# Final residual turned to channel layout by VectorE block transposes and a DRAM round trip instead of TensorE, with stores moved into the second phase

A Trainium2 kernel in raw Bass, reviewed for correctness before it was run.

## The reference

~~~python
import numpy as np
import jax
import jax.numpy as jnp
def _softmax(x, axis=-1):
    return jax.nn.softmax(x, axis=axis)
def _gelu(x):
    return jax.nn.gelu(x, approximate=True)
def _silu(x):
    return jax.nn.silu(x)
def _sigmoid(x):
    return jax.nn.sigmoid(x)
def _layernorm(x, axis=-1, eps=1e-05):
    m = jnp.mean(x, axis=axis, keepdims=True)
    v = jnp.var(x, axis=axis, keepdims=True)
    return (x - m) / jnp.sqrt(v + eps)
def _scatter_add(tgt, idx, src, axis=0):
    return tgt.at[idx].add(src)
def _segment_sum(src, seg, n):
    return jax.ops.segment_sum(src, seg, n)
kernel_name = 'mk_conv_attn_hybrid_d2_conv_nchw512_r2_f0da52'
def setup_inputs(seed: int=0):
    np.random.seed(seed)
    _w = jnp.asarray
    def _rec_inputs():
        import jax
        import jax.numpy as jnp
        _gk = jax.random.key(seed)
        x = 7.22e-05 + 1 * jax.random.normal(jax.random.fold_in(_gk, 1), (16, 256, 32, 32), jnp.float32)
        return x
    x = _rec_inputs()
    def _L0_conv_setup():
        import jax, jax.numpy as jnp
        import numpy as np
        GROUPS = 8
        EPS = 1e-05
        def group_norm(x, w, b, groups=GROUPS, eps=EPS):
            B, C, H, W = x.shape
            xg = x.reshape(B, groups, C // groups, H, W)
            mean = xg.mean(axis=(2, 3, 4), keepdims=True)
            var = xg.var(axis=(2, 3, 4), keepdims=True)
            xg = (xg - mean) * jax.lax.rsqrt(var + eps)
            x = xg.reshape(B, C, H, W)
            return x * w[None, :, None, None] + b[None, :, None, None]
        key = jax.random.key(seed)
        ks = jax.random.split(key, 7)
        C = 256
        x = jax.random.normal(ks[0], (16, C, 32, 32), dtype=jnp.float32)
        norm_w = jnp.ones((C,), dtype=jnp.float32)
        norm_b = jnp.zeros((C,), dtype=jnp.float32)
        s = 1.0 / np.sqrt(C)
        qkv_w = jax.random.uniform(ks[1], (3 * C, C), jnp.float32, -s, s)
        qkv_b = jax.random.uniform(ks[2], (3 * C,), jnp.float32, -s, s)
        proj_w = jax.random.uniform(ks[3], (C, C), jnp.float32, -s, s)
        proj_b = jax.random.uniform(ks[4], (C,), jnp.float32, -s, s)
        return {'x': x, 'norm_w': norm_w, 'norm_b': norm_b, 'qkv_w': qkv_w, 'qkv_b': qkv_b, 'proj_w': proj_w, 'proj_b': proj_b}
    _L0_conv_all = _L0_conv_setup()
    _L0_conv_in = {k: v for k, v in _L0_conv_all.items() if k in ('norm_w', 'norm_b', 'qkv_w', 'qkv_b', 'proj_w', 'proj_b')}
    del _L0_conv_all
    def _L1_attn_setup():
        import jax, jax.numpy as jnp
        import numpy as np
        EPS = 1e-12
        key = jax.random.key(seed)
        x = jax.random.normal(key, (8, 1024, 256), dtype=jnp.float32)
        return {'x': x}
    _L1_attn_all = _L1_attn_setup()
    _L1_attn_in = {k: v for k, v in _L1_attn_all.items() if k in ()}
    del _L1_attn_all
    def _L1_ffn_setup():
        import jax, jax.numpy as jnp
        import numpy as np
        IN_FEATURES = 256
        FEATURES = 256
        BATCH, SEQ = (8, 4096)
        def _ste(x_orig, y_proc):
            return x_orig + jax.lax.stop_gradient(y_proc - x_orig)
        key = jax.random.key(seed)
        kx, kw = jax.random.split(key)
        x = jax.random.normal(kx, (BATCH, SEQ, IN_FEATURES), dtype=jnp.float32)
        weight = jax.random.normal(kw, (IN_FEATURES, FEATURES), dtype=jnp.float32) / np.sqrt(IN_FEATURES)
        bias = jnp.zeros((FEATURES,), dtype=jnp.float32)
        return {'x': x, 'weight': weight, 'bias': bias}
    _L1_ffn_all = _L1_ffn_setup()
    _L1_ffn_in = {k: v for k, v in _L1_ffn_all.items() if k in ('weight', 'bias')}
    del _L1_ffn_all
    return {'x': x, 'L0_conv_norm_w': _L0_conv_in['norm_w'], 'L0_conv_norm_b': _L0_conv_in['norm_b'], 'L0_conv_qkv_w': _L0_conv_in['qkv_w'], 'L0_conv_qkv_b': _L0_conv_in['qkv_b'], 'L0_conv_proj_w': _L0_conv_in['proj_w'], 'L0_conv_proj_b': _L0_conv_in['proj_b'], 'L1_ffn_weight': _L1_ffn_in['weight'], 'L1_ffn_bias': _L1_ffn_in['bias']}
def reference(x, L0_conv_norm_w, L0_conv_norm_b, L0_conv_qkv_w, L0_conv_qkv_b, L0_conv_proj_w, L0_conv_proj_b, L1_ffn_weight, L1_ffn_bias):
    import jax
    import jax.numpy as jnp
    def _L0_conv_ref(x, norm_w, norm_b, qkv_w, qkv_b, proj_w, proj_b):
        import jax, jax.numpy as jnp
        import numpy as np
        GROUPS = 8
        EPS = 1e-05
        def group_norm(x, w, b, groups=GROUPS, eps=EPS):
            B, C, H, W = x.shape
            xg = x.reshape(B, groups, C // groups, H, W)
            mean = xg.mean(axis=(2, 3, 4), keepdims=True)
            var = xg.var(axis=(2, 3, 4), keepdims=True)
            xg = (xg - mean) * jax.lax.rsqrt(var + eps)
            x = xg.reshape(B, C, H, W)
            return x * w[None, :, None, None] + b[None, :, None, None]
        B, C, H, W = x.shape
        h_in = x
        xn = group_norm(x, norm_w, norm_b)
        qkv = jnp.einsum('oc,bchw->bohw', qkv_w, xn) + qkv_b[None, :, None, None]
        q, k, v = jnp.split(qkv, 3, axis=1)
        q = q.reshape(B, C, H * W)
        k = k.reshape(B, C, H * W)
        v = v.reshape(B, C, H * W)
        attn = jnp.einsum('bci,bcj->bij', q, k) / jnp.sqrt(jnp.asarray(C, x.dtype))
        attn = jax.nn.softmax(attn, axis=-1)
        out = jnp.einsum('bij,bcj->bci', attn, v).reshape(B, C, H, W)
        out = jnp.einsum('oc,bchw->bohw', proj_w, out) + proj_b[None, :, None, None]
        return h_in + out
    def _L1_attn_ref(x):
        import jax, jax.numpy as jnp
        import numpy as np
        EPS = 1e-12
        xn = x / (jnp.linalg.norm(x, axis=-1, keepdims=True) + EPS)
        scores = jnp.einsum('bid,bjd->bij', xn, xn)
        scores = scores * scores
        weights = jax.nn.softmax(scores, axis=-1)
        context = jnp.einsum('bij,bjd->bid', weights, x)
        return context
    def _L1_ffn_ref(x, weight, bias):
        import jax, jax.numpy as jnp
        import numpy as np
        IN_FEATURES = 256
        FEATURES = 256
        BATCH, SEQ = (8, 4096)
        def _ste(x_orig, y_proc):
            return x_orig + jax.lax.stop_gradient(y_proc - x_orig)
        weight_centered = weight - jnp.mean(weight)
        weight_bin = jnp.sign(weight_centered)
        weight_bin_ste = _ste(weight, weight_bin)
        scale_gamma = jnp.mean(jnp.abs(weight))
        effective_weight = weight_bin_ste * scale_gamma
        y = jnp.dot(x, effective_weight) + bias
        act_clipped = jnp.clip(y, -1.0, 1.0)
        quant_dequant = jnp.round(act_clipped * 7.0) / 7.0
        return _ste(y, quant_dequant)
    def _gn(v, G=32, eps=1e-05):
        B_, C_, H_, W_ = v.shape
        g = v.reshape(B_, G, C_ // G, H_, W_)
        m = jnp.mean(g, axis=(2, 3, 4), keepdims=True)
        s = jnp.var(g, axis=(2, 3, 4), keepdims=True)
        return ((g - m) / jnp.sqrt(s + eps)).reshape(v.shape)
    def _ln_c(v, eps=1e-06):
        m = jnp.mean(v, axis=1, keepdims=True)
        s = jnp.var(v, axis=1, keepdims=True)
        return (v - m) / jnp.sqrt(s + eps)
    def _ln_t(v, eps=1e-05):
        m = jnp.mean(v, axis=-1, keepdims=True)
        s = jnp.var(v, axis=-1, keepdims=True)
        return (v - m) / jnp.sqrt(s + eps)
    def _to_tokens(v):
        B_, C_, H_, W_ = v.shape
        return v.reshape(B_, C_, H_ * W_).transpose(0, 2, 1)
    def _from_tokens(t, like):
        B_, C_, H_, W_ = like.shape
        return t.transpose(0, 2, 1).reshape(B_, C_, H_, W_)
    x = _L0_conv_ref(x, L0_conv_norm_w, L0_conv_norm_b, L0_conv_qkv_w, L0_conv_qkv_b, L0_conv_proj_w, L0_conv_proj_b)
    t = _to_tokens(x)
    t = t + _L1_attn_ref(_ln_t(t))
    t = t + _L1_ffn_ref(_ln_t(t), L1_ffn_weight, L1_ffn_bias)
    x = _from_tokens(t, x)
    return x
_drawn_inputs = setup_inputs
def setup_inputs(seed=0):
    import zlib
    import numpy as np
    out = dict(_drawn_inputs(seed))
    spreads = {'L0_conv_norm_w': (1.0, 0.6), 'L0_conv_norm_b': (0.0, 0.1), 'L1_ffn_bias': (0.0, 0.1)}
    factors = {}
    for name, (base, spread) in spreads.items():
        noise = np.random.default_rng([zlib.crc32(name.encode()), seed]).standard_normal(out[name].shape)
        drawn = base * np.exp(spread * noise) if base else spread * noise
        out[name] = jnp.asarray(drawn.astype(out[name].dtype))
    for name, factor in factors.items():
        out[name] = (out[name] * factor).astype(out[name].dtype)
    return out
~~~

## The kernel before

This version passed the check below.

Parts that the change does not touch are left out, as marked.

~~~python
import math
from contextlib import ExitStack
import concourse.bass as bass
from concourse import mybir
F32 = mybir.dt.float32
F32R = mybir.dt.float32r
ALU = mybir.AluOpType
ACT = mybir.ActivationFunctionType
AX = mybir.AxisListType
P = 128
BANK = 512
Q = 32
GROUPS = 8
GN_EPS = 1e-5
LN_EPS = 1e-5
NORM_EPS = 1e-12
LEVELS = 7.0
ROUND = 1.5 * 2.0 ** 23
def build(nc, x, norm_w, norm_b, qkv_w, qkv_b, proj_w, proj_b, ffn_w, ffn_b, out):
    B, C, H, W = x.shape
    N = H * W
    KC = C // P
    NT = N // P
    HALF = N // 2
    HT = NT // 2
    ROOT_C = math.sqrt(C)
    DEEP = 4
    PARTS = [(J, 0, (J + 1) * P) for J in range(NT - 1)] + [(NT - 1, 0, HALF), (NT - 1, HALF, N)]
    NP = len(PARTS)
    SQ = P // Q
# ... lines 31 to 33 left out
    SENT = NT - 1
    SENT_OF = [(SENT + 1) // 2, SENT // 2]
    GROUP_OF = [g for g, (n0, n1) in enumerate(GROUPS1) for _ in range(n0, n1)]
# ... lines 37 to 44 left out
    with ExitStack() as ctx:
        def sb(name, shape, dt=F32):
            return ctx.enter_context(nc.sbuf_tensor(name, shape, dt))
        def ps(name, shape):
            return ctx.enter_context(nc.psum_tensor(name, shape, F32))
        def sem(name):
            return ctx.enter_context(nc.semaphore(name))
        ident = sb("ident", [P, P])
        group_mean = sb("group_mean", [P, P])
        ones = sb("ones", [P, P])
        powers = sb("powers", [P, 2, HT])
        minus_half = powers[:, 0, :]
        minus_one = sb("minus_one", [P, HT])
        eps_or_none = sb("eps_or_none", [P, 2, HT])
        ln_eps = eps_or_none[:, 0, :]
        norm_eps = sb("norm_eps", [P, HT])
        qk_hi = sb("qk_hi", [P, KC, C], F32R)
        qk_lo = sb("qk_lo", [P, KC, C], F32R)
# ... lines 63 to 78 left out
        x_tok = sb("x_tok", [P, NT, C])
        tok = sb("tok", [P, NT, C])
        ln_x = sb("ln_x", [P, DEEP, C])
        cos_x = sb("cos_x", [P, DEEP, C])
        val = sb("val", [P, NT, 2 * C + 2], F32R)
        tokT_hi = sb("tokT_hi", [P, KC, N], F32R)
        tokT_lo = sb("tokT_lo", [P, KC, N], F32R)
        ln2 = sb("ln2", [P, NT, C])
        expo = sb("expo", [P, DEEP, N])
        y_sb = sb("y_sb", [P, 2, KC, HALF])
        prob = sb("prob", [P, 2, NT, N], F32R)
        a_hi = prob[:, 0, 0:KC, :]
        a_lo = prob[:, 0, KC:2 * KC, :]
        v = prob[:, 0, 2 * KC:2 * KC + NT // 2, :].rearrange("p a (t c) -> p (a t) c", t=2)
        eT_slots = [prob[:, 1, 2 * i:2 * i + 2, :] for i in (2, 3, 0)]
        eT_hi = [eT_slots[n % 3][:, 0] for n in range(SENT)] + [prob[:, 1, 2, :]]
        eT_lo = [eT_slots[n % 3][:, 1] for n in range(SENT)] + [prob[:, 1, 3, :]]
        e_turned = x_norm
        e_back = sb("e_back", [P, 2, SQ, NT * Q])
        x_quad = e_back[:, :, :, :].rearrange("p s i f -> p (s i) f")
        e_scratch = nc.dram_tensor("e_scratch", (NT, P, N), F32).ap()
        e2_scratch = nc.dram_tensor("e2_scratch", (len(E2G), P, (NT - 1) * P), F32).ap()
        ln2_scratch = nc.dram_tensor("ln2_scratch", (2, P, N), F32).ap()
        ln2_in = ln2_scratch.rearrange("h (q c) (b f) -> h b c q f", q=SQ, b=SQ)
        ln2_back = [expo[:, 2], expo[:, 3]]
        e2_flat = x_tok[:, :, :].rearrange("p n c -> p (n c)")
        e_in = e_scratch.rearrange("n (i j) (q f) -> n q j i f", i=SQ, q=SQ)
        gn_stats = sb("gn_stats", [P, KC, 2, 6])
        gn_mv = sb("gn_mv", [P, KC, 2])
        gn_m = sb("gn_m", [P, KC])
        gn_d = sb("gn_d", [P, KC])
        gn_e = sb("gn_e", [P, KC])
        gn_v = sb("gn_v", [P, KC])
        gn_r = sb("gn_r", [P, KC])
        gn_a = sb("gn_a", [P, KC])
        gn_ma = sb("gn_ma", [P, KC])
        gn_b = sb("gn_b", [P, KC])
        neg_max = sb("neg_max", [P, NT])
        row_sum1 = sb("row_sum1", [P, NT])
        inv_sum1 = sb("inv_sum1", [P, NT])
        ln_stats = sb("ln_stats", [P, NT, 6])
# ... lines 120 to 136 left out
        inv_sum2 = sb("inv_sum2", [P, NT])
        qkv_ld = tok[:, :, :].rearrange("p t c -> p (t c)")[:, 0:3 * KC * C].rearrange("p (t c) -> p t c", c=C)
        proj_ld = ln2[:, 0:KC, :]
        ffn_ld = ln2[:, KC:2 * KC, :]
        above = ln2[:, 2 * KC:3 * KC, :]
        below = ln2[:, 3 * KC:4 * KC, :]
        projT = expo[:, 0, 0:KC * C].rearrange("p (t c) -> p t c", c=C)
        bv_wide = expo[:, 1, 0:KC * P].rearrange("p (t c) -> p t c", c=P)
# ... lines 145 to 222 left out
        t2_steps = sem("t2_steps")
        t2_made = sem("t2_made")
        ln2_stats_made = sem("ln2_stats_made")
        ln2_mv_made = sem("ln2_mv_made")
        ln2_pool = sem("ln2_pool")
        ln2_scale = sem("ln2_scale")
        ln2_made = sem("ln2_made")
        ln2_turned = sem("ln2_turned")
        ln2_written = [sem("ln2_written0"), sem("ln2_written1")]
        ln2_landed = [sem("ln2_landed0"), sem("ln2_landed1")]
        ln2T_up = sem("ln2T_up")
        ln2T_hi_made = sem("ln2T_hi_made")
        ln2T_made = sem("ln2T_made")
        y_up = sem("y_up")
        y_made = sem("y_made")
        clip_made = sem("clip_made")
        q_steps = sem("q_steps")
        q_made = sem("q_made")
        tT_up = sem("tT_up")
        out_made = sem("out_made")
        last_steps = sem("last_steps")
        last_out = sem("last_out")
        stored = [sem("stored0"), sem("stored1")]
        NORM_LOADS, FFN_LOADS = 16 * 2, 16 * 3
        block = ctx.enter_context(nc.Block())
        y_turn = [turn[:, m * HALF:(m + 1) * HALF] for m in range(KC)]
        y_wide = [wide[0][:, m * HALF:(m + 1) * HALF] for m in range(KC)]
        PLACES = dict(y=[y_turn, y_turn], tT=[turn, turn])
        LAST = dict(ln2T=[wide[1], turn], y=[y_wide, [narrow[0][:, :], narrow[1][:, :]]], tT=[wide[1], wide[0]])
        def tile(t):
            return slice(t * P, (t + 1) * P)
        def by_tile(a):
            return a.rearrange("p (n q t) -> p q n t", q=SQ, t=Q)
        def by_quad(a):
            return a.rearrange("p (q n t) -> p q n t", q=SQ, t=Q)
        def offset(J):
# ... lines 259 to 273 left out
        def _(sp):
            def load_x(b):
                for k in range(KC):
                    sp.dma_start(x_raw[:, k], x_d[b, :, k]).then_inc(x_loaded[k], 16)
            def store(f, hf):
                sp.wait_ge(out_made, 2 * f + hf + 1)
                for k in range(KC):
                    sp.dma_start(out_quad_d[f, k, :, :, hf * P:(hf + 1) * P],
                                 y_sb[:, hf, k].rearrange("p (q f) -> p q f", q=SQ)).then_inc(stored[hf], 16)
            def store_last(hf, k):
                sp.wait_ge(last_out, KC * hf + k + 1)
                sp.dma_start(out_quad_d[B - 1, k, :, :, hf * P:(hf + 1) * P],
                             y_sb[:, hf, k].rearrange("p (q f) -> p q f", q=SQ)).then_inc(stored[hf], 16)
            def load_quads(b):
                for q in range(SQ):
# ... lines 289 to 312 left out
                sp.wait_ge(e1_written[n % 2], due)
                if n < 2:
                    sp.wait_ge(quad_turned[n], due)
                else:
                    sp.wait_ge(eT_made[n % 2], due)
                for q in range(SQ):
                    sp.dma_start(e_back[q * Q:(q + 1) * Q, n % 2], e_in[n, q]).then_inc(e1_landed[n % 2], 16)
            def send_ln2(f, hf):
                sp.wait_ge(ln2_turned, 2 * f + hf + 1)
                sp.dma_start(ln2_scratch[hf], e_turned[:, hf]).then_inc(ln2_written[hf], 16)
            def fetch_ln2(f, hf):
                sp.wait_ge(ln2_written[hf], 16 * (f + 1))
                back = ln2_back[hf].rearrange("p (q f) -> p q f", q=SQ)
                for c in range(SQ):
                    sp.dma_start(back[c * Q:(c + 1) * Q], ln2_in[hf, c]).then_inc(ln2_landed[hf], 16)
            def send2(b, g):
                sp.wait_ge(e2_turned, (NT - 1) * b + E2G[g][-1])
                sp.dma_start(e2_scratch[g, :, 0:e2_width(g) * P], e2_sent(g)).then_inc(e2_written[e2_slot(g)], 16)
            def fetch2(b, g):
                due = 16 * e2_count(b, g)
                sp.wait_ge(e2_written[e2_slot(g)], due)
                if g >= 2:
                    sp.wait_ge(e2T_made[e2_slot(g)], due)
                source = e2_scratch[g, :, 0:e2_width(g) * P].rearrange("(i t) (q f) -> q t i f", t=Q, q=SQ)
                back = e2_back(g).rearrange("p (i f) -> p i f", i=SQ)
                for q in range(SQ):
                    sp.dma_start(back[q * Q:(q + 1) * Q], source[q]).then_inc(e2_landed[e2_slot(g)], 16)
            def second(b):
                send2(b, 0)
                fetch2(b, 0)
                send2(b, 1)
                send2(b, 2)
                fetch2(b, 1)
                send2(b, 3)
                fetch2(b, 2)
                send2(b, 4)
                fetch2(b, 3)
                fetch2(b, 4)
            def front(b, f):
                if f is not None:
                    for hf in range(2):
                        send_ln2(f, hf)
                        fetch_ln2(f, hf)
                for n in range(SENT):
                    send(b, n)
                    fetch(b, n)
                if f is not None:
                    store(f, 0)
                    store(f, 1)
            reload(1)
            front(0, None)
            reload_quads(1)
            second(0)
            with sp.Fori(1, B - 1) as b:
                reload(b + 1)
                front(b, b - 1)
                reload_quads(b + 1)
                second(b)
            front(B - 1, B - 2)
            second(B - 1)
            for hf in range(2):
                for k in range(KC):
                    store_last(hf, k)
            sp.wait_ge(stored[0], 16 * KC * B)
            sp.wait_ge(stored[1], 16 * KC * B)
        @block.tensor
        def _(pe):
            def three(parts, outs, first=True, last=True):
                for i, (lhsT, rhs) in enumerate(parts):
                    for o, r in zip(outs, rhs):
                        mm = pe.matmul(o, lhsT, r, start=first and i == 0, stop=last and i == len(parts) - 1)
                return mm
            def query_weights(k):
                pe.wait_ge(qkv_loaded, 16)
                for o in range(KC):
                    mm = pe.matmul(wide[0][:, k * C:(k + 1) * C], qkv_ld[:, o, tile(k)], qkv_ld[:, KC + o, :],
                                   start=o == 0, stop=o == KC - 1)
                if k == KC - 1:
                    mm.then_inc(prep_pe, 1)
            def prepare():
                pe.wait_ge(proj_loaded, 16)
                for j in range(KC):
                    for i in range(KC):
                        mm = pe.transpose(turn[:, j * C + i * P:j * C + (i + 1) * P],
                                          proj_ld[:, i, tile(j)], ident[:, :])
                mm.then_inc(prep_pe, 1)
                pe.wait_ge(gn_var, 1)
                pe.wait_ge(qkv_b_loaded, 16)
                for k in range(KC):
                    for o in range(KC):
                        mm = pe.matmul(narrow[1][:, k:k + 1], qkv_ld[:, KC + o, tile(k)], qkv_b_c[:, o:o + 1],
                                       start=o == 0, stop=o == KC - 1)
                mm.then_inc(prep_pe, 1)
                pe.wait_ge(prep_act, 1)
                for k in range(KC):
                    for o in range(KC):
                        mm = pe.matmul(wide[1][:, k * C:(k + 1) * C], qkv_ld[:, 2 * KC + o, tile(k)], projT[:, o, :],
                                       start=o == 0, stop=o == KC - 1)
                mm.then_inc(prep_pe, 1)
# ... lines 412 to 506 left out
            def scores2(b, u):
# ... lines 508 to 523 left out
                three(parts, [wide[J % 2][:, o + s.start:o + s.stop] for s in cuts]).then_inc(s2_up, 1)
            def product2_block(b, n, j, first, last):
                if j < n:
                    g = E2G_OF[n]
                    pe.wait_ge(e2T_made[e2_slot(g)], 16 * (e2_count(b, g) + 1))
                hi, lo = prob[:, 0, j, tile(n)], prob[:, 1, j, tile(n)]
                w = C + 2
                o = out2[n % 4]
                pe.matmul(o[:, 0:w], hi, val[:, j, 0:w], start=j == first, stop=False)
                pe.matmul(o[:, 0:C], hi, val[:, j, w:w + C], start=False, stop=False, skip_group_check=True)
                mm = pe.matmul(o[:, 0:w], lo, val[:, j, 0:w], start=False, stop=j == last)
                if j == last:
                    mm.then_inc(pv2_up, 1)
            def products2_begin(b):
# ... lines 538 to 554 left out
            def product2(b, n):
                if n >= 4:
                    pe.wait_ge(t2_made, NT * b + n - 3)
                elif n == 3:
                    pe.wait_ge(cosT_made, N1 * b + N1)
                if n == HT:
                    pe.wait_ge(p_last_made, 2 * b + 2)
                for j in range(NT):
                    product2_block(b, n, j, 0, 7)
            def turn_ln2(f, hf, places):
                for t in range(HT):
                    pe.wait_ge(ln2_made, NT * f + HT * hf + t + 1)
                    for k in range(KC):
                        mm = pe.transpose(places["ln2T"][hf][:, k * HALF + t * P:k * HALF + (t + 1) * P],
                                          ln2[:, HT * hf + t, tile(k)], ident[:, :])
                mm.then_inc(ln2T_up, 1)
            def ffn(f, hf):
                pe.wait_ge(ln2T_made, 2 * f + hf + 1)
                for m in range(KC):
                    for k in range(KC):
                        for part in (tokT_lo, tokT_hi):
                            mm = pe.matmul(PLACES["y"][hf][m], sign_w[:, k, tile(m)],
                                           part[:, k, hf * HALF:(hf + 1) * HALF],
                                           start=k == 0 and part is tokT_lo, stop=k == KC - 1 and part is tokT_hi)
                mm.then_inc(y_up, 1)
            def ffn_last(f, hf, places):
                for m in range(KC):
                    for k in range(KC):
                        if m == 0:
                            pe.wait_ge(ln2T_made, 2 * f + KC * hf + k + 1)
                        for part in (tokT_lo, tokT_hi):
                            mm = pe.matmul(places["y"][hf][m], sign_w[:, k, tile(m)],
                                           part[:, k, hf * HALF:(hf + 1) * HALF],
                                           start=k == 0 and part is tokT_lo, stop=k == KC - 1 and part is tokT_hi)
                    mm.then_inc(y_up, 1)
            def turn_t(f, hf, places=PLACES):
                for k in range(KC):
                    for t in range(HT):
                        mm = pe.transpose(places["tT"][hf][:, k * HALF + t * P:k * HALF + (t + 1) * P],
                                          tok[:, HT * hf + t, tile(k)], ident[:, :])
                mm.then_inc(tT_up, 1)
            def front(b, f, more):
                if f is not None:
                    pe.wait_ge(sq2_made, NP * f + NP)
                queries(b, 0)
                if f is None:
                    weight_sums()
                queries(b, 1)
                if f is None:
                    pe.wait_ge(prep_dve, 10)
                else:
                    pe.wait_ge(t2_made, NT * f + NT)
                values(b, 0)
                values(b, 1)
                scores1(b, 0)
                scores1(b, 1)
                values(b, 2)
                values(b, 3)
                if f is not None:
                    ffn(f, 0)
                scores1(b, 2)
                scores1(b, 3)
                if more:
                    pe.wait_ge(v_made, 4 * b + 4)
                    group_means(b + 1)
                if f is not None:
                    pe.wait_ge(y_made, 4 * f + 2)
                    ffn(f, 1)
                scores1(b, 4)
                if more:
                    group_vars(b + 1)
                if f is not None:
                    pe.wait_ge(y_made, 4 * f + 4)
                    turn_t(f, 0)
                product1(b, 0)
                scores1(b, 5)
                if f is not None:
                    pe.wait_ge(out_made, 2 * f + 1)
                    turn_t(f, 1)
                if more:
                    pe.wait_ge(gn_var, b + 2)
                product1(b, 1)
                scores1(b, 6)
                product1(b, 2)
                scores1(b, 7)
                product1(b, 3)
                turn_cos(b, 0)
                if f is not None:
                    pe.wait_ge(out_made, 2 * f + 2)
                turn_last_e1(b)
                product1(b, 4)
                scores2(b, 0)
                scores2(b, 1)
                product1(b, 5)
                product1(b, 6)
                turn_cos(b, 1)
                product1(b, 7)
                scores2(b, 2)
                turn_cos(b, 2)
                scores2(b, 3)
                products2_begin(b)
                scores2(b, 4)
                turn_cos(b, 3)
                scores2(b, 5)
                scores2(b, 6)
                scores2(b, 7)
                scores2(b, 8)
            def back(b):
                products2_end(b)
                for n in range(2, NT):
# ... lines 665 to 673 left out
            with pe.Fori(1, B - 1) as b:
                back(b - 1)
                front(b, b - 1, True)
            back(B - 2)
            front(B - 1, B - 2, False)
            f = B - 1
# ... lines 680 to 686 left out
            turn_ln2(f, 1, LAST)
            turn_t(f, 0, LAST)
            pe.wait_ge(y_made, 4 * f + KC)
            turn_t(f, 1, LAST)
            ffn_last(f, 1, LAST)
        @block.scalar
        def _(act):
            def normalise(b, k, again):
                act.wait_ge(gn_scale, b + 1)
                if again:
                    act.wait_ge(e2_written[k], 16 * E2_OF[k] * b)
                act.activation(by_tile(x_norm[:, k]), by_quad(x_raw[:, k]), ACT.Identity, bias=gn_b[:, k:k + 1],
                               scale=gn_a[:, k:k + 1]).then_inc(xn_made, 1)
            def norm_hi(b, k, again):
# ... lines 701 to 786 left out
            def ln2T_hi(f, hf):
                act.wait_ge(ln2_landed[hf], 16 * SQ * (f + 1))
                for k in range(KC):
                    last = act.activation(
                        tokT_hi[:, k, hf * HALF:(hf + 1) * HALF].rearrange("p (n q t) -> p n q t", q=SQ, t=Q),
                        ln2_back[hf].rearrange("p (q k n t) -> p k n q t", q=SQ, k=KC, t=Q)[:, k], ACT.Copy)
                last.then_inc(ln2T_hi_made, 1)
            def ln2T_hi_last(f, hf, places):
                act.wait_ge(ln2T_up, hf + 1)
                for k in range(KC):
                    act.activation(tokT_hi[:, k, hf * HALF:(hf + 1) * HALF],
                                   places["ln2T"][hf][:, k * HALF:(k + 1) * HALF], ACT.Copy).then_inc(ln2T_hi_made, 1)
            def ffn_out(f, hf, reuse):
                act.wait_ge(y_up, 2 * f + hf + 1)
                if reuse:
                    act.wait_ge(stored[hf], 16 * KC * f)
                for m in range(KC):
                    act.activation(by_quad(y_sb[:, hf, m]), by_tile(PLACES["y"][hf][m]), ACT.Identity,
                                   bias=ffn_b_c[:, m:m + 1], scale=w_mean[:, 1:2]).then_inc(y_made, 1)
            def ffn_out_last(f, hf, places):
                act.wait_ge(stored[hf], 16 * KC * f)
                for m in range(KC):
                    act.wait_ge(y_up, 2 * f + KC * hf + m + 1)
                    act.activation(by_quad(y_sb[:, hf, m]), by_tile(places["y"][hf][m]), ACT.Identity,
                                   bias=ffn_b_c[:, m:m + 1], scale=w_mean[:, 1:2]).then_inc(y_made, 1)
            def front(b, f, more, reuse=True):
                if f is not None:
# ... lines 814 to 883 left out
                exp2(b, 8)
            def back(b, more):
                e2T_hi(b, 3)
                e2T_hi(b, 4)
# ... lines 888 to 926 left out
        def _(dve):
# ... lines 928 to 933 left out
            def prepare():
# ... lines 935 to 944 left out
                for o in range(KC):
                    last = dve.tensor_scalar(bv_wide[:, o, :], ones[:, :], qkv_b_c[:, 2 * KC + o:2 * KC + o + 1],
                                             None, ALU.mult)
                last.then_inc(prep_dve, 1)
                first_norm_lo(0)
                dve.wait_ge(prep_pe, 3)
# ... lines 951 to 959 left out
                dve.tensor_tensor(out_bias[:, :], narrow[0][:, 0:C], out_bias[:, :], ALU.add
                                  ).then_inc(prep_dve, 1)
                dve.tensor_reduce(w_sum[:, 0:1], ffn_ld, AX.XY, ALU.add).then_inc(prep_dve, 1)
            def weight_means():
                dve.wait_ge(prep_pe, 6)
# ... lines 965 to 987 left out
            def gn_variance(b):
                dve.wait_ge(gn_var_up, b + 1)
                dve.tensor_scalar(gn_v[:, :], gn_up, GN_EPS, None, ALU.add).then_inc(gn_var, 1)
            def x_tokens(b, g):
                dve.wait_ge(quad_biased, 2 * b + g + 1)
# ... lines 993 to 995 left out
            def query_lo(b, m):
                dve.wait_ge(a_hi_made, 2 * b + m + 1)
                dve.scalar_tensor_tensor(a_lo[:, m], wide[m][:, :], a_bias[:, m:m + 1], a_hi[:, m].bitcast(F32),
                                         ALU.add, ALU.subtract).then_inc(a_made, 1)
            def value_lo(b, p):
                dve.wait_ge(v_hi_made, 4 * b + p + 1)
# ... lines 1002 to 1007 left out
            def e1_turn(b, n, f=None):
# ... lines 1009 to 1013 left out
                dve.transpose(e_turned[:, n % 2].rearrange("p (q n t) -> p n q t", q=SQ, n=NT),
                              expo[:, n % DEEP].rearrange("p (n q t) -> p n q t", q=SQ, n=NT)).then_inc(e1_turned, 1)
            def e1T_lo(b, n):
                dve.wait_ge(eT_hi_made, SENT * b + n + 1)
                dve.tensor_sub(eT_lo[n].rearrange("p (n i t) -> p n i t", n=NT, i=SQ),
# ... lines 1019 to 1024 left out
            def residual1(b, n):
# ... lines 1026 to 1032 left out
                dve.scalar_tensor_tensor(tok[:, n], out1[n][:, 0:C], inv_sum1[:, n:n + 1], x_tok[:, n],
                                         ALU.mult, ALU.add).then_inc(t1_made, 1)
                dve.wait_ge(t1_made, i + 1)
                dve.bn_stats(ln_stats[:, n, :], tok[:, n]).then_inc(ln1_stats_made, 1)
                aside(ln1_stats_made, i + 1)
                dve.bn_aggr(ln_mv[:, n, :], ln_stats[:, n, :]).then_inc(ln1_mv_made, 1)
# ... lines 1039 to 1063 left out
            def e2T_lo(b, J):
                g, m = E2G_OF[J], e2_first(J)
                dve.wait_ge(e2T_hi_made, (NT - 1) * b + J)
                back = e2_back(g).rearrange("p (i n t) -> p n i t", i=SQ, t=Q)[:, m:m + J]
                low = dve.tensor_sub(prob[:, 1, 0:J, tile(J)].rearrange("p n (i t) -> p n i t", i=SQ), back,
                                     prob[:, 0, 0:J, tile(J)].rearrange("p n (i t) -> p n i t", i=SQ).bitcast(F32))
                if J == E2G[g][-1]:
                    low.then_inc(e2T_made[e2_slot(g)], 16)
            def residual2(b, n):
# ... lines 1073 to 1075 left out
                dve.wait_ge(t2_steps, i + 1)
                dve.scalar_tensor_tensor(tok[:, n], out2[n % 4][:, 0:C], inv_sum2[:, n:n + 1], tok[:, n],
                                         ALU.mult, ALU.add).then_inc(t2_made, 1)
                dve.wait_ge(t2_made, i + 1)
                dve.bn_stats(ln2_stats[:, n, :], tok[:, n]).then_inc(ln2_stats_made, 1)
                aside(ln2_stats_made, i + 1)
                dve.bn_aggr(ln2_mv[:, n, :], ln2_stats[:, n, :]).then_inc(ln2_mv_made, 1)
            def ln2_turn(f, hf):
                dve.wait_ge(ln2_made, NT * f + HT * (hf + 1))
                dve.wait_ge(xn_hi_made, KC * f + KC + hf + 1)
                dve.wait_ge(xn_lo_made, KC * f + KC + hf + 1)
                for k in range(KC):
                    last = dve.transpose(
                        e_turned[:, hf].rearrange("p (c k n t) -> p k n c t", c=SQ, k=KC, t=Q)[:, k],
                        ln2[:, HT * hf:HT * (hf + 1), tile(k)].rearrange("p n (c t) -> p n c t", t=Q))
                last.then_inc(ln2_turned, 1)
            def ln2T_lo(f, hf):
                dve.wait_ge(ln2T_hi_made, 2 * f + hf + 1)
                for k in range(KC):
                    hi = tokT_hi[:, k, hf * HALF:(hf + 1) * HALF].rearrange("p (n q t) -> p n q t", q=SQ, t=Q)
                    lo = tokT_lo[:, k, hf * HALF:(hf + 1) * HALF].rearrange("p (n q t) -> p n q t", q=SQ, t=Q)
                    last = dve.tensor_sub(
                        lo, ln2_back[hf].rearrange("p (q k n t) -> p k n q t", q=SQ, k=KC, t=Q)[:, k], hi.bitcast(F32))
                last.then_inc(ln2T_made, 1)
            def ln2T_lo_last(f, hf, places):
                half = slice(hf * HALF, (hf + 1) * HALF)
                for k in range(KC):
                    dve.wait_ge(ln2T_hi_made, 2 * f + KC * hf + k + 1)
                    dve.tensor_sub(tokT_lo[:, k, half], places["ln2T"][hf][:, k * HALF:(k + 1) * HALF],
                                   tokT_hi[:, k, half].bitcast(F32)).then_inc(ln2T_made, 1)
            def clip(f, hf):
                dve.wait_ge(y_made, 4 * f + 2 * hf + 2)
                dve.tensor_scalar(y_sb[:, hf], y_sb[:, hf], 1.0, -1.0, ALU.min, ALU.max).then_inc(clip_made, 1)
            def round_last(f, hf, m):
                y, i = y_sb[:, hf, m], 3 * (KC * hf + m)
                dve.wait_ge(y_made, 4 * f + KC * hf + m + 1)
                dve.tensor_scalar(y, y, 1.0, -1.0, ALU.min, ALU.max).then_inc(last_steps, 1)
                dve.wait_ge(last_steps, i + 1)
                dve.tensor_scalar(y, y, LEVELS, ROUND, ALU.mult, ALU.add).then_inc(last_steps, 1)
                dve.wait_ge(last_steps, i + 2)
                dve.tensor_scalar(y, y, -ROUND, 1.0 / LEVELS, ALU.add, ALU.mult).then_inc(last_steps, 1)
            def output_last(hf, m, places):
                dve.wait_ge(tT_up, 2 * (B - 1) + hf + 1)
                dve.wait_ge(last_steps, 3 * (KC * hf + m + 1))
                y = by_quad(y_sb[:, hf, m])
                dve.tensor_tensor(y, by_tile(places["tT"][hf][:, m * HALF:(m + 1) * HALF]), y, ALU.add
                                  ).then_inc(last_out, 1)
            def output(f, hf):
                dve.wait_ge(tT_up, 2 * f + hf + 1)
                dve.wait_ge(q_made, 2 * f + hf + 1)
                for k in range(KC):
                    y = by_quad(y_sb[:, hf, k])
                    last = dve.tensor_tensor(y, by_tile(PLACES["tT"][hf][:, k * HALF:(k + 1) * HALF]), y, ALU.add)
                last.then_inc(out_made, 1)
            def front(b, f, more):
                if f is None:
                    dve.wait_ge(prep_dve, 8)
                    dve.transpose(quad_bias[:, :, :], out_bias[:, :].rearrange("p (cb cc) -> p cb cc", cc=Q)
                                  ).then_inc(quad_bias_made, 1)
                    weight_means()
                if more:
                    gn_sums(b + 1, 0)
                query_lo(b, 0)
                if f is not None:
                    ln2_turn(f, 1)
                query_lo(b, 1)
                value_lo(b, 0)
                value_lo(b, 1)
                if f is None:
                    dve.wait_ge(prep_act, 2)
                x_tokens(b, 0)
                row_max(b, 0)
                if f is not None:
                    ln2T_lo(f, 0)
                e1_turn(b, 0, f)
# ... lines 1151 to 1153 left out
                value_lo(b, 2)
                value_lo(b, 3)
                if more:
                    gn_sums(b + 1, 1)
                if f is not None:
                    ln2T_lo(f, 1)
                row_max(b, 2)
                if f is not None:
                    clip(f, 0)
                e1_turn(b, 2)
                row_max(b, 3)
                if more:
                    gn_deviation(b + 1)
                e1T_lo(b, 0)
                e1_turn(b, 3)
                if f is not None:
                    clip(f, 1)
                row_max(b, 4)
                if more:
                    gn_variance(b + 1)
                if f is not None:
                    output(f, 0)
                e1_turn(b, 4)
                e1T_lo(b, 1)
                residual1(b, 0)
                row_max(b, 5)
                e1T_lo(b, 2)
                e1_turn(b, 5)
                residual1(b, 1)
                row_max(b, 6)
                e1T_lo(b, 3)
                e1_turn(b, 6)
                if f is not None:
                    output(f, 1)
                row_max(b, 7)
                e1T_lo(b, 4)
                cosT_lo(b, 0)
                e1T_lo(b, 5)
                residual1(b, 2)
                residual1(b, 3)
                e1T_last_lo(b)
                e1T_lo(b, 6)
                residual1(b, 4)
                residual1(b, 5)
                e2_hi(b, 0)
                e2_hi(b, 1)
                residual1(b, 6)
                cosT_lo(b, 1)
                residual1(b, 7)
                cosT_lo(b, 2)
                if f is None:
                    signs()
                e2_turn(b, 1)
                e2_hi(b, 2)
                e2_turn(b, 2)
                e2_hi(b, 3)
                e2_turn(b, 3)
                cosT_lo(b, 3)
                e2_hi(b, 4)
                e2_turn(b, 4)
                e2_hi(b, 5)
                e2_turn(b, 5)
                e2_hi(b, 6)
                e2_turn(b, 6)
                e2T_lo(b, 1)
                e2T_lo(b, 2)
                e2_hi(b, 7)
                e2_last_lo(b, 7)
                e2_hi(b, 8)
# ... lines 1223 to 1226 left out
                e2T_lo(b, 5)
            def back(b):
                for n in range(3):
                    residual2(b, n)
                e2T_lo(b, 6)
                residual2(b, 3)
                e2T_lo(b, 7)
                for n in range(HT, NT):
                    residual2(b, n)
                ln2_turn(b, 0)
# ... lines 1237 to 1242 left out
            with dve.Fori(1, B - 1) as b:
                back(b - 1)
                front(b, b - 1, True)
            back(B - 2)
            front(B - 1, B - 2, False)
            f = B - 1
# ... lines 1249 to 1252 left out
            e2T_lo(f, 7)
            for n in range(HT, NT - 1):
                residual2(f, n)
            ln2T_lo_last(f, 0, LAST)
# ... lines 1257 to 1266 left out
        def _(pool):
# ... lines 1268 to 1346 left out
            def bias_quads(b, g):
                pool.wait_ge(quad_loaded, 16 * SQ * (b + 1))
                pool.tensor_tensor(e_back[:, g], e_back[:, g],
                                   quad_bias[:, SQ * g:SQ * (g + 1), 0:1].broadcast_to([P, SQ, NT * Q]),
                                   ALU.add).then_inc(quad_biased, 1)
            def layer_norm2(b, g):
                coefficients(N2 * b + g, NT * b + GROUPS2[g][1], GROUPS2[g], ln2_mv_made, ln2_mv, ln2_v, ln2_r,
# ... lines 1354 to 1357 left out
            def quantise(f, hf):
                i = 2 * f + hf
                aside(hf, clip_made, i + 1)
                pool.tensor_scalar(y_sb[:, hf], y_sb[:, hf], LEVELS, ROUND, ALU.mult, ALU.add).then_inc(q_steps, 1)
                aside(hf, q_steps, i + 1)
                pool.tensor_scalar(y_sb[:, hf], y_sb[:, hf], -ROUND, 1.0 / LEVELS, ALU.add, ALU.mult
                                   ).then_inc(q_made, 1)
            def front(b, f, more):
# ... lines 1366 to 1389 left out
                e2_lo(b, 6)
            def back(b, more):
                if more:
                    for k in range(KC):
# ... lines 1394 to 1412 left out
_INS = ['x', 'L0_conv_norm_w', 'L0_conv_norm_b', 'L0_conv_qkv_w', 'L0_conv_qkv_b', 'L0_conv_proj_w',
        'L0_conv_proj_b', 'L1_ffn_weight', 'L1_ffn_bias']
def kernel(**inputs):
# ... lines 1416 to 1421 left out
    for name in _INS:
        a = np.ascontiguousarray(inputs[name])
        arrays[f"in_{name}"] = a
        args.append(nc.dram_tensor(f"in_{name}", a.shape, mb.dt.from_np(a.dtype), kind="ExternalInput").ap())
    shape = arrays["in_x"].shape
    out = nc.dram_tensor("out", shape, mb.dt.from_np(np.dtype("float32")), kind="ExternalOutput").ap()
# ... lines 1428 to 1430 left out
~~~

## The change

For every image but the last, the token tensor `tok` no longer goes through TensorE transposes into the PSUM area `turn` before the final add. VectorE transposes it in 32x32 blocks into the finished `ln2` buffer (`tok_turn`). The sync queue writes that to `tok_scratch` and reads it back with the blocks placed by channel, and `output` adds it to `y_sb` from SBUF in one instruction per half. This frees TensorE time and the `turn` banks in the middle of `front`, and the stores of image f move into `second`. The last image keeps its TensorE tail.

~~~diff
--- before.py
+++ after.py
@@ -100,8 +100,11 @@
         e2_scratch = nc.dram_tensor("e2_scratch", (len(E2G), P, (NT - 1) * P), F32).ap()
         ln2_scratch = nc.dram_tensor("ln2_scratch", (2, P, N), F32).ap()
         ln2_in = ln2_scratch.rearrange("h (q c) (b f) -> h b c q f", q=SQ, b=SQ)
         ln2_back = [expo[:, 2], expo[:, 3]]
+        tok_scratch = nc.dram_tensor("tok_scratch", (2, P, N), F32).ap()
+        tok_in = tok_scratch.rearrange("h (q c) (b f) -> h b c q f", q=SQ, b=SQ)
+        tok_squares = [ln2[:, HT * hf:HT * (hf + 1), :].rearrange("p n c -> p (n c)") for hf in range(2)]
         e2_flat = x_tok[:, :, :].rearrange("p n c -> p (n c)")
         e_in = e_scratch.rearrange("n (i j) (q f) -> n q j i f", i=SQ, q=SQ)
         gn_stats = sb("gn_stats", [P, KC, 2, 6])
         gn_mv = sb("gn_mv", [P, KC, 2])
@@ -239,8 +242,11 @@
         q_steps = sem("q_steps")
         q_made = sem("q_made")
         tT_up = sem("tT_up")
         out_made = sem("out_made")
+        tok_turned = sem("tok_turned")
+        tok_written = [sem("tok_written0"), sem("tok_written1")]
+        tok_landed = [sem("tok_landed0"), sem("tok_landed1")]
         last_steps = sem("last_steps")
         last_out = sem("last_out")
         stored = [sem("stored0"), sem("stored1")]
         NORM_LOADS, FFN_LOADS = 16 * 2, 16 * 3
@@ -324,8 +330,16 @@
                 sp.wait_ge(ln2_written[hf], 16 * (f + 1))
                 back = ln2_back[hf].rearrange("p (q f) -> p q f", q=SQ)
                 for c in range(SQ):
                     sp.dma_start(back[c * Q:(c + 1) * Q], ln2_in[hf, c]).then_inc(ln2_landed[hf], 16)
+            def send_tok(f, hf):
+                sp.wait_ge(tok_turned, 2 * f + hf + 1)
+                sp.dma_start(tok_scratch[hf], tok_squares[hf]).then_inc(tok_written[hf], 16)
+            def fetch_tok(f, hf):
+                sp.wait_ge(tok_written[hf], 16 * (f + 1))
+                back = tok_squares[hf].rearrange("p (q f) -> p q f", q=SQ)
+                for c in range(SQ):
+                    sp.dma_start(back[c * Q:(c + 1) * Q], tok_in[hf, c]).then_inc(tok_landed[hf], 16)
             def send2(b, g):
                 sp.wait_ge(e2_turned, (NT - 1) * b + E2G[g][-1])
                 sp.dma_start(e2_scratch[g, :, 0:e2_width(g) * P], e2_sent(g)).then_inc(e2_written[e2_slot(g)], 16)
             def fetch2(b, g):
@@ -336,11 +350,15 @@
                 source = e2_scratch[g, :, 0:e2_width(g) * P].rearrange("(i t) (q f) -> q t i f", t=Q, q=SQ)
                 back = e2_back(g).rearrange("p (i f) -> p i f", i=SQ)
                 for q in range(SQ):
                     sp.dma_start(back[q * Q:(q + 1) * Q], source[q]).then_inc(e2_landed[e2_slot(g)], 16)
-            def second(b):
+            def second(b, f):
                 send2(b, 0)
+                if f is not None:
+                    store(f, 0)
                 fetch2(b, 0)
+                if f is not None:
+                    store(f, 1)
                 send2(b, 1)
                 send2(b, 2)
                 fetch2(b, 1)
                 send2(b, 3)
@@ -356,21 +374,23 @@
                 for n in range(SENT):
                     send(b, n)
                     fetch(b, n)
                 if f is not None:
-                    store(f, 0)
-                    store(f, 1)
+                    for hf in range(2):
+                        send_tok(f, hf)
+                    for hf in range(2):
+                        fetch_tok(f, hf)
             reload(1)
             front(0, None)
             reload_quads(1)
-            second(0)
+            second(0, None)
             with sp.Fori(1, B - 1) as b:
                 reload(b + 1)
                 front(b, b - 1)
                 reload_quads(b + 1)
-                second(b)
+                second(b, b - 1)
             front(B - 1, B - 2)
-            second(B - 1)
+            second(B - 1, B - 2)
             for hf in range(2):
                 for k in range(KC):
                     store_last(hf, k)
             sp.wait_ge(stored[0], 16 * KC * B)
@@ -586,9 +606,9 @@
                             mm = pe.matmul(places["y"][hf][m], sign_w[:, k, tile(m)],
                                            part[:, k, hf * HALF:(hf + 1) * HALF],
                                            start=k == 0 and part is tokT_lo, stop=k == KC - 1 and part is tokT_hi)
                     mm.then_inc(y_up, 1)
-            def turn_t(f, hf, places=PLACES):
+            def turn_t(f, hf, places):
                 for k in range(KC):
                     for t in range(HT):
                         mm = pe.transpose(places["tT"][hf][:, k * HALF + t * P:k * HALF + (t + 1) * P],
                                           tok[:, HT * hf + t, tile(k)], ident[:, :])
@@ -622,16 +642,10 @@
                     ffn(f, 1)
                 scores1(b, 4)
                 if more:
                     group_vars(b + 1)
-                if f is not None:
-                    pe.wait_ge(y_made, 4 * f + 4)
-                    turn_t(f, 0)
                 product1(b, 0)
                 scores1(b, 5)
-                if f is not None:
-                    pe.wait_ge(out_made, 2 * f + 1)
-                    turn_t(f, 1)
                 if more:
                     pe.wait_ge(gn_var, b + 2)
                 product1(b, 1)
                 scores1(b, 6)
@@ -639,9 +653,9 @@
                 scores1(b, 7)
                 product1(b, 3)
                 turn_cos(b, 0)
                 if f is not None:
-                    pe.wait_ge(out_made, 2 * f + 2)
+                    pe.wait_ge(y_made, 4 * f + 4)
                 turn_last_e1(b)
                 product1(b, 4)
                 scores2(b, 0)
                 scores2(b, 1)
@@ -1102,8 +1116,15 @@
                 for k in range(KC):
                     dve.wait_ge(ln2T_hi_made, 2 * f + KC * hf + k + 1)
                     dve.tensor_sub(tokT_lo[:, k, half], places["ln2T"][hf][:, k * HALF:(k + 1) * HALF],
                                    tokT_hi[:, k, half].bitcast(F32)).then_inc(ln2T_made, 1)
+            def tok_turn(f, hf):
+                dve.wait_ge(t2_made, NT * f + HT * (hf + 1))
+                for k in range(KC):
+                    last = dve.transpose(
+                        tok_squares[hf].rearrange("p (c k n t) -> p k n c t", c=SQ, k=KC, t=Q)[:, k],
+                        tok[:, HT * hf:HT * (hf + 1), tile(k)].rearrange("p n (c t) -> p n c t", t=Q))
+                last.then_inc(tok_turned, 1)
             def clip(f, hf):
                 dve.wait_ge(y_made, 4 * f + 2 * hf + 2)
                 dve.tensor_scalar(y_sb[:, hf], y_sb[:, hf], 1.0, -1.0, ALU.min, ALU.max).then_inc(clip_made, 1)
             def round_last(f, hf, m):
@@ -1120,14 +1141,13 @@
                 y = by_quad(y_sb[:, hf, m])
                 dve.tensor_tensor(y, by_tile(places["tT"][hf][:, m * HALF:(m + 1) * HALF]), y, ALU.add
                                   ).then_inc(last_out, 1)
             def output(f, hf):
-                dve.wait_ge(tT_up, 2 * f + hf + 1)
+                dve.wait_ge(tok_landed[hf], 16 * SQ * (f + 1))
                 dve.wait_ge(q_made, 2 * f + hf + 1)
-                for k in range(KC):
-                    y = by_quad(y_sb[:, hf, k])
-                    last = dve.tensor_tensor(y, by_tile(PLACES["tT"][hf][:, k * HALF:(k + 1) * HALF]), y, ALU.add)
-                last.then_inc(out_made, 1)
+                y = y_sb[:, hf].rearrange("p k (q f) -> p k q f", q=SQ)
+                dve.tensor_tensor(y, tok_squares[hf].rearrange("p (q k f) -> p k q f", q=SQ, k=KC), y, ALU.add
+                                  ).then_inc(out_made, 1)
             def front(b, f, more):
                 if f is None:
                     dve.wait_ge(prep_dve, 8)
                     dve.transpose(quad_bias[:, :, :], out_bias[:, :].rearrange("p (cb cc) -> p cb cc", cc=Q)
@@ -1165,17 +1185,17 @@
                 if more:
                     gn_deviation(b + 1)
                 e1T_lo(b, 0)
                 e1_turn(b, 3)
+                e1T_lo(b, 1)
                 if f is not None:
                     clip(f, 1)
                 row_max(b, 4)
                 if more:
                     gn_variance(b + 1)
                 if f is not None:
-                    output(f, 0)
+                    tok_turn(f, 0)
                 e1_turn(b, 4)
-                e1T_lo(b, 1)
                 residual1(b, 0)
                 row_max(b, 5)
                 e1T_lo(b, 2)
                 e1_turn(b, 5)
@@ -1183,9 +1203,9 @@
                 row_max(b, 6)
                 e1T_lo(b, 3)
                 e1_turn(b, 6)
                 if f is not None:
-                    output(f, 1)
+                    tok_turn(f, 1)
                 row_max(b, 7)
                 e1T_lo(b, 4)
                 cosT_lo(b, 0)
                 e1T_lo(b, 5)
@@ -1203,8 +1223,11 @@
                 cosT_lo(b, 2)
                 if f is None:
                     signs()
                 e2_turn(b, 1)
+                if f is not None:
+                    output(f, 0)
+                    output(f, 1)
                 e2_hi(b, 2)
                 e2_turn(b, 2)
                 e2_hi(b, 3)
                 e2_turn(b, 3)
~~~

## The check

The check is the build for the chip, then a run in the instruction-level simulator with its race detector on. The run must end, and the outputs must be finite and agree with the reference within bounds. The ways it can end:

A. it passes
B. a data race: two accesses to the same memory (SBUF, PSUM or DRAM) that nothing orders, a PSUM bank conflict among them
C. a semaphore race: a wait that different increments can meet, or an increment or clear that is not ordered with a wait and can change what the wait sees
D. deadlock or hang: instructions wait on each other for ever, whether the build finds the cycle, the simulator stops, or the run times out
E. NaN or inf turns up in an output or on the way
F. wrong values: finite, but they differ from the reference by more than the check allows
G. a read of memory that was never written or still holds another tile's data, or an access out of bounds
H. the build refuses the kernel: no space, an operand or instruction that the hardware rules do not allow, or a check of the builder such as low-precision accumulation
I. the chip stops the program with an error

## The review, before the run

**`ln2` as `tok_squares`.** In the steady state its last reader for image f is `ln2_turn(f, hf)`, on VectorE, and the wait of `ln2T_lo(f, hf)` on `ln2T_hi_made`, ahead of `tok_turn(f, hf)`, follows that read through `ln2_turned`, the DMAs and ScalarE. The next writer is the second layer norm of image f+1. It follows `ln2_mv_made` of that image, which VectorE raises in `back`, after `output(f, 1)`. Safe.

**DMA chain.** `send_tok` waits for `tok_turned` at 2f+hf+1, and each `tok_turn` adds one. `fetch_tok` waits for `tok_written[hf]` at 16(f+1) before overwriting the buffer that the send read. `output` waits for `tok_landed[hf]` at 64(f+1), and four DMAs of 16 make 64 per image. The next `send_tok` into the same scratch follows `output(f)` through VectorE order. Safe.

**`tok` reuse.** `tok_turn(f, 0)` reads tiles 0 to 3 before `residual1(b, 0)` writes tile 0. `tok_turn(f, 1)` reads tiles 4 to 7 after only tiles 0 and 1 are rewritten. Safe, since `residual1` waits for `t1_steps` of its own reciprocal, issued after those reads, before it writes `tok`.

**Layout.** After the block transpose, partition (q, cc) holds columns (c, k, n, t). `tok_in` moves this to partition (c, cc) with columns (q, k, n, t). `output` reads `"p (q k f) -> p k q f"` against `y_sb` in (q, n, t) order. The indices agree and match the existing `ln2` route.

**PSUM `turn`.** The last reader of `turn` in `front` ahead of `turn_last_e1(b)` is now `ffn_out(f, 1)`. `pe.wait_ge(y_made, 4 * f + 4)` stands before `turn_last_e1(b)`. The position and purpose match the old `out_made` wait.

**Stores.** `store(f, hf)` now follows `send2(b, 0)`, which needs `e2_turn(b, 2)`. VectorE runs `output` before that turn, and the sync queue issued both fetches earlier. `stored[hf]` still reaches 16·KC·(f+1) before `ffn_out(f+1)` needs it, and 16·KC·(B-1) before `ffn_out_last`. No cycle here.

**Moved `e1T_lo(b, 1)`.** It now precedes `row_max(b, 4)`. If ScalarE issues its high half for block 1 after the exponentials of block 4, the two engines wait on each other. The ScalarE order is not shown, so this stays open; it would also be a hang.

**`tT_up`, the place to trust least.** The only increment is at the end of `turn_t`: `mm.then_inc(tT_up, 1)`. Before the change, `front` called `turn_t(f, 0)` and `turn_t(f, 1)` for f = 0 to B-2. With B = 16 that made 30, and the two `LAST` calls brought it to 31 and 32.

The change deletes both calls in `front`. Only `turn_t(f, 0, LAST)` and `turn_t(f, 1, LAST)` remain, so `tT_up` ends at 2.

The tail's consumer is untouched. `output_last` still begins with `dve.wait_ge(tT_up, 2 * (B - 1) + hf + 1)`, which asks for 31 when hf is 0 and 32 when hf is 1. The hunk that edits `output` starts two lines below this wait, so the diff does not rebase it. The neighbouring tail wait `act.wait_ge(ln2T_up, hf + 1)` shows the count that fits a semaphore raised only in the tail.

VectorE therefore blocks at its first `output_last`. `last_out` is raised only there, so `store_last` blocks the sync queue at `sp.wait_ge(last_out, KC * hf + k + 1)`. The final `stored` waits are never met. All earlier images can finish; the run stops in the tail of image 15.

**Build and space.** No new SBUF is taken, five semaphores are added, and the access patterns resemble existing ones. No race visible in the loop comes before the tail. The Trainium skill's page on debugging hangs names an unsatisfiable semaphore wait as a usual cause of a kernel hang; this is such a wait.

Chances: A 2%, B 3%, C 1%, D 91%, E 0.5%, F 1%, G 0.5%, H 1%, I 0%.

Forecast: D

## The result

The version deadlocked.

~~~text
DeadlockException: Deadlock detected!
simulate(): machine quiescent with 5 timeline(s) still parked — deadlock:
  core 0 I-5271: parked on SemWait { wait: SyncWait { sync_type: semaphore, id: 198, ant_name: Some("tT_up"), wait_mode: sem_ge_imm, wait_value: Some(31), wait_reg: None }, receive_overhead_ns: 11 }
  core 0 I-554: parked on SemWait { wait: SyncWait { sync_type: semaphore, id: 206, ant_name: Some("last_out"), wait_mode: sem_ge_imm, wait_value: Some(1), wait_reg: None }, receive_overhead_ns: 0 }
  core 0 I-5802: parked on SemWait { wait: SyncWait { sync_type: semaphore, id: 97, ant_name: Some("barrier_Pool_Activation_PE_DVE_SP_release"), wait_mode: sem_ge_imm, wait_value: Some(1), wait_reg: None }, receive_overhead_ns: 4 }
  core 0 I-5804: parked on SemWait { wait: SyncWait { sync_type: semaphore, id: 97, ant_name: Some("barrier_Pool_Activation_PE_DVE_SP_release"), wait_mode: sem_ge_imm, wait_value: Some(1), wait_reg: None }, receive_overhead_ns: 12 }
  core 0 I-5810: parked on SemWait { wait: SyncWait { sync_type: semaphore, id: 96, ant_name: Some("barrier_Pool_Activation_PE_DVE_SP_gather"), wait_mode: sem_ge_imm, wait_value: Some(4), wait_reg: None }, receive_overhead_ns: 8 }
  The program has branches, so an instruction said to be still to come may never run.
  Core 0: DVE is stuck at I-5271 (EventSemaphore, just before kernel.py:1142): tT_up (Sem198) is 2 and must be >= 31. Everything found on this core that adds to it has run; PE I-3105 (Matmult, kernel.py:613) is the last in program order.
  Core 0: SP is stuck at I-554 (DMACopy, kernel.py:291): last_out (Sem206) is 0 and must be >= 1. DVE I-5272 (TensorTensor, kernel.py:1142) would add 1, but comes 1 instruction after I-5271, where DVE is stuck; 3 more instructions would add to it.
  Core 0: PE is stuck at I-5804 (EventSemaphore, just after kernel.py:606): barrier_Pool_Activation_PE_DVE_SP_release (Sem97) is 0 and must be >= 1. PL I-5811 (EventSemaphore) would add 4, but comes 1 instruction after I-5810, where PL is stuck.
  Core 0: PL is stuck at I-5810 (EventSemaphore, just after kernel.py:1335): barrier_Pool_Activation_PE_DVE_SP_gather (Sem96) is 2 and must be >= 4. SP I-5807 (Drain, just after kernel.py:291) would add 1, but comes 6 instructions after I-554, where SP is stuck; 1 more instruction would add to it.
  Core 0: ACT is stuck at I-5802 (EventSemaphore, just after kernel.py:824): barrier_Pool_Activation_PE_DVE_SP_release (Sem97) is 0 and must be >= 1. PL I-5811 (EventSemaphore) would add 4, but comes 1 instruction after I-5810, where PL is stuck.
~~~

## The repair

A later version passed the same check. Against the failing version:

~~~diff
--- before.py
+++ after.py
@@ -1130,19 +1130,19 @@
             def round_last(f, hf, m):
                 y, i = y_sb[:, hf, m], 3 * (KC * hf + m)
                 dve.wait_ge(y_made, 4 * f + KC * hf + m + 1)
                 dve.tensor_scalar(y, y, 1.0, -1.0, ALU.min, ALU.max).then_inc(last_steps, 1)
                 dve.wait_ge(last_steps, i + 1)
                 dve.tensor_scalar(y, y, LEVELS, ROUND, ALU.mult, ALU.add).then_inc(last_steps, 1)
                 dve.wait_ge(last_steps, i + 2)
                 dve.tensor_scalar(y, y, -ROUND, 1.0 / LEVELS, ALU.add, ALU.mult).then_inc(last_steps, 1)
             def output_last(hf, m, places):
-                dve.wait_ge(tT_up, 2 * (B - 1) + hf + 1)
+                dve.wait_ge(tT_up, hf + 1)
                 dve.wait_ge(last_steps, 3 * (KC * hf + m + 1))
                 y = by_quad(y_sb[:, hf, m])
                 dve.tensor_tensor(y, by_tile(places["tT"][hf][:, m * HALF:(m + 1) * HALF]), y, ALU.add
                                   ).then_inc(last_out, 1)
             def output(f, hf):
                 dve.wait_ge(tok_landed[hf], 16 * SQ * (f + 1))
                 dve.wait_ge(q_made, 2 * f + hf + 1)
                 y = y_sb[:, hf].rearrange("p k (q f) -> p k q f", q=SQ)
                 dve.tensor_tensor(y, tok_squares[hf].rearrange("p (q k f) -> p k q f", q=SQ, k=KC), y, ALU.add
~~~

## Why

**The fault.** `tT_up` counts finished `turn_t` calls. Its only increment in the printed code is the last line of `turn_t`, `mm.then_inc(tT_up, 1)`, and the tool reports that every instruction it found adding to this semaphore has run.

Before the change, `front` called `turn_t(f, 0)` and `turn_t(f, 1)` whenever f was not None. With B = 16, f takes 0 to 13 in the `Fori` loop and 14 in `front(B - 1, B - 2, False)`. That is 15 images and 30 increments. The tail's `turn_t(f, 0, LAST)` and `turn_t(f, 1, LAST)` brought the count to 31 and 32.

The tail's consumer was written for that total: `dve.wait_ge(tT_up, 2 * (B - 1) + hf + 1)` asks for 31 at hf = 0 and 32 at hf = 1.

The change deletes both calls in `front` and moves `output` onto `tok_landed`. The two `LAST` calls remain, so `tT_up` can only reach 2. The line in `output_last` was left as it stood.

**The order of events.**

- In TensorE's program, both `LAST` transposes come before the end of the block. They ran, and `tT_up` became 2. PE I-3105 at kernel.py:613 is the last instruction that adds to it.
- In VectorE's program, I-5271 stands just before the add of `output_last`. It asks for 31. This waiter has no holder still to come, because nothing left on the core adds to `tT_up`. It is a count that cannot be met and not a cycle of two engines.
- In the sync queue's program, I-554 is the DMA of `store_last`, waiting for `last_out` ≥ 1. The instruction that would add it, DVE I-5272, comes one instruction after I-5271. SP therefore waits for DVE.
- PE, ACT and Pool are parked in the closing barrier. Pool waits for 4 arrivals and sees 2. The message names SP I-5807, a Drain six instructions after I-554, as one missing increment, with one more instruction also to come. PE and ACT wait for Pool's release. These three are consequences.

**The repair.** It changes one line, to `dve.wait_ge(tT_up, hf + 1)`. The first `LAST` call raises the count to 1 and the second to 2. Both come from TensorE in program order, so 1 means that half 0 is turned and 2 that half 1 is turned.

This cures the fault. The wait still stands before the reads of `places["tT"][hf]`, which `turn_t(f, hf, LAST)` writes. No ordering is dropped. The later version passed the same check, race detector included. The repair touches no other line.

**What is not settled.** The failing run stopped before any output was compared, so it says nothing by itself about values. The pass of the later version shows that the new DRAM round trip, the moved stores and the moved `e1T_lo(b, 1)` meet the check. Whether the change made the kernel faster is not shown.

## On a chip

A chip would very probably hang as well, because no instruction is left that could raise `tT_up` from 2 to 31, whatever the timing; the run would end in a timeout. This rests on the code's counts and on the Trainium skill's page on debugging hangs, which lists unsatisfiable semaphore waits among the causes of a hang. A run on a chip is not run.

## The review in hindsight

The review was right, in letter and cause. The deciding step was to take the semaphore whose producers the change had deleted, count its increments before (30, then 31 and 32) and after (2), and find the printed wait still written against the old total. It also noticed that the hunk for `output` starts two lines below the stale wait, so the diff could not have altered it.

The forecast matched the message closely: VectorE at 31 with the count at 2, then the sync queue at `last_out`.

It left one item open, the earlier place of `e1T_lo(b, 1)` against a ScalarE order that stands in lines left out. The run closes that item: VectorE went through `front` for every image and reached the tail, so that move did not block it.

## What to carry to other kernels

When a change removes calls that increment a semaphore, list every wait on that semaphore, including those in prologue and tail code that the diff does not show, and recount the totals with real trip numbers. A tail wait of the form `2 * (B - 1) + hf + 1` contains the loop's share of the count; once the loop no longer produces, it must be rebased. In a deadlock message, start with the waiter for which everything that adds to its semaphore has already run, since the other parked engines here only followed from it.
